# A change to a kernel

A Trainium2 kernel in Tile for eight cores. Each change is traced through the code before it is run; then its result is given, and at the end why.

## The inputs

From the reference program:

~~~python
kernel_name = 'mk_macaron_d1_jaxref_r8_ecfd3b'
~~~

The reference program's inputs, by name, type and shape, before any split over the cores:

~~~text
L0_attn_x: bfloat16 [8, 256, 128]
L0_attn_Wq: bfloat16 [512, 128]
L0_attn_Wk: bfloat16 [512, 128]
L0_attn_Wv: bfloat16 [1024, 128]
L0_attn_Wg: bfloat16 [1024, 128]
L0_attn_Wo: bfloat16 [128, 1024]
L0_attn_gn_weight: bfloat16 [1024]
L0_attn_gn_bias: bfloat16 [1024]
L0_ffn_ln1_g: bfloat16 [128]
L0_ffn_ln1_b: bfloat16 [128]
L0_ffn_w_qkv: bfloat16 [128, 384]
L0_ffn_b_qkv: bfloat16 [384]
L0_ffn_w_o: bfloat16 [128, 128]
L0_ffn_b_o: bfloat16 [128]
L0_ffn_ln2_g: bfloat16 [128]
L0_ffn_ln2_b: bfloat16 [128]
L0_ffn_gate_w: bfloat16 [128, 8]
L0_ffn_gate_b: bfloat16 [8]
L0_ffn_W1: bfloat16 [8, 128, 512]
L0_ffn_b1: bfloat16 [8, 512]
L0_ffn_W2: bfloat16 [8, 512, 128]
L0_ffn_b2: bfloat16 [8, 128]
~~~

## The kernel

This version passes the check below.

~~~python
import numpy as np
import ml_dtypes
import concourse.bass as bass
import concourse.tile as tile
from concourse import mybir
F32 = mybir.dt.float32
BF = mybir.dt.bfloat16
I32 = mybir.dt.int32
AF = mybir.ActivationFunctionType
ALU = mybir.AluOpType
AX = mybir.AxisListType
EPS = 1e-5
LIMIT = 60.0
SC = 8.0 ** -0.5
CF = 0.25
KB = 1.0 / (128.0 * CF)
MESH = ("core_a", "core_b", "hbm")
def input_shard_spec():
    return {"L0_attn_x": (MESH, None, None)}
def _tables():
    p = np.arange(128)
    t = np.arange(256, dtype=np.float64)
    inv = 1.0 / 10000.0 ** ((p % 32) * 2 / 64.0)
    ang = t[None, :] * inv[:, None]
    sgn = np.where(p % 64 < 32, -1.0, 1.0)[:, None]
    tab = np.zeros((128, 4, 2, 2, 256))
    for ot in range(4):
        h = ot * 2 + p // 64
        s = np.log2(1.0 - 2.0 ** (-5.0 - h))
        gq = 2.0 ** (t[None, :] * s[:, None]) / 8.0
        gk = 2.0 ** (-t[None, :] * s[:, None])
        tab[:, ot, 0, 0] = np.cos(ang) * gq
        tab[:, ot, 0, 1] = np.sin(ang) * gq * sgn
        tab[:, ot, 1, 0] = np.cos(ang) * gk
        tab[:, ot, 1, 1] = np.sin(ang) * gk * sgn
    return tab.reshape(128, -1).astype(np.float32).astype(ml_dtypes.bfloat16)
def kernel(tc, ins, outs):
    nc = tc.nc
    out = outs[0]
    I = {k.replace("L0_", ""): v for k, v in ins.items()}
    with tc.sbuf_pool(name="w", bufs=1) as W, tc.sbuf_pool(name="act", bufs=1) as P, \
            tc.sbuf_pool(name="rot", bufs=3) as R2, \
            tc.psum_pool(name="pa", bufs=2) as PA, tc.psum_pool(name="pb", bufs=4) as PB:
        cnt = [0]
        def pa(dt=F32):
            cnt[0] += 1
            return PA.tile([128, 1024], dt, tag="A", name=f"pa{cnt[0]}")
        def pb(dt=F32, n=512):
            cnt[0] += 1
            return PB.tile([128, n], dt, tag="B", name=f"pb{cnt[0]}")
        def sb(shape, dt, name):
            cnt[0] += 1
            return P.tile(shape, dt, name=f"{name}_{cnt[0]}")
        def wt(shape, dt, name):
            return W.tile(shape, dt, name=name)
        with tc.manual_schedule():
            body(nc, tc, I, W, R2, pa, pb, sb, wt)
            x3 = body.x3
            every = W.tile([128, 8, 256], BF, name="every")
            with tc.collective(replica_groups=[list(range(8))], shared_outs=[every[:]], sems=1) as cc:
                (recv,) = cc.sems
                cc.remote_dma_broadcast_einops(every[:], x3[:], remote_sem=recv, repeat="R p f -> S p R f")
                cc.wait_inc(recv, 16, acquire=[every[:]])
        ov = out[:, :, :].rearrange("r (p a) d -> p r a d", a=2)
        nc.sync.dma_start(out=ov, in_=every[:].rearrange("p r (a d) -> p r a d", a=2))
def body(nc, tc, I, W, R2, pa, pb, sb, wt):
    V, S, G, T = nc.vector, nc.scalar, nc.gpsimd, nc.tensor
    with tc.manual_schedule():
        S.preload_act_table_set("natural_log_exp_and_others")
        tab_d = nc.inline_tensor(_tables(), name="tab_d")
        x0 = wt([128, 2, 128], BF, "x0")
        nc.sync.dma_start(out=x0[:], in_=I["attn_x"][0].rearrange("(p a) d -> p a d", a=2))
        vb = wt([128, 8], BF, "vb")
        vg = wt([8, 2, 128], BF, "vg")
        def vload(eng, c0, name, n=1):
            eng.dma_start(out=vb[:, c0:c0 + n], in_=I[name].rearrange("(c p) -> p c", p=128),
                          allow_slow_non_contiguous=True)
        vload(nc.sync, 0, "ffn_ln1_g")
        vload(nc.sync, 1, "ffn_ln1_b")
        wqkv = wt([128, 384], BF, "wqkv")
        nc.sync.dma_start(out=wqkv[:], in_=I["ffn_w_qkv"][:, :])
        vload(nc.sync, 2, "ffn_b_qkv", 3)
        w1 = wt([128, 8, 512], BF, "w1")
        w2 = wt([128, 8, 4, 128], BF, "w2")
        def wload(dst, name, e, pat, **kw):
            nc.sync.dma_start(out=dst[:, e], in_=I[name][e].rearrange(pat, **kw))
        vload(nc.sync, 5, "ffn_ln2_g")
        vload(nc.sync, 6, "ffn_ln2_b")
        b1b = wt([128, 8, 512], BF, "b1b")
        def b1load(e):
            nc.sync.dma_start(out=b1b[:, e, :].rearrange("p e f -> p (e f)"),
                              in_=I["ffn_b1"][e].rearrange("e f -> (e f)").rearrange("(o n) -> o n", o=1)
                              .to_broadcast([128, 2048]))
        wload(w1, "ffn_W1", slice(0, 4), "e d f -> d e f")
        woTf = wt([128, 128], BF, "woTf")
        nc.sync.dma_start_transpose(out=woTf[:], in_=I["ffn_w_o"][:, :])
        wo_f = wt([128, 128], BF, "wo_f")
        nc.sync.dma_start(out=wo_f[:], in_=I["ffn_w_o"][:, :])
        vload(nc.sync, 7, "ffn_b_o")
        b1load(slice(0, 4))
        gw_b = wt([128, 8], BF, "gw_b")
        nc.sync.dma_start(out=gw_b[:], in_=I["ffn_gate_w"][:, :])
        gb_bc = wt([128, 8], BF, "gb_bc")
        nc.sync.dma_start(out=gb_bc[:], in_=I["ffn_gate_b"].rearrange("(o d) -> o d", o=1).to_broadcast([128, 8]))
        wload(w1, "ffn_W1", slice(4, 8), "e d f -> d e f")
        b2r = wt([8, 128], BF, "b2r")
        nc.sync.dma_start(out=b2r[:], in_=I["ffn_b2"][:, :])
        b1load(slice(4, 8))
        wload(w2, "ffn_W2", slice(0, 4), "e (p j) d -> p e j d", j=4)
        wload(w2, "ffn_W2", slice(4, 8), "e (p j) d -> p e j d", j=4)
        nv = wt([128, 8, 128], BF, "nv")
        nc.sync.dma_start(out=nv[:], in_=I["attn_Wv"].rearrange("(a p) i -> p a i", p=128))
        wqT = wt([128, 2, 2, 512], BF, "wqT")
        nc.sync.dma_start_transpose(out=wqT[:, 0, 0, :], in_=I["attn_Wq"][:, :])
        nc.sync.dma_start_transpose(out=wqT[:, 1, 0, :], in_=I["attn_Wk"][:, :])
        wgT = wt([128, 1024], BF, "wgT")
        nc.sync.dma_start_transpose(out=wgT[:], in_=I["attn_Wg"][:, :])
        tab = wt([128, 4, 2, 2, 256], BF, "tab")
        nc.sync.dma_start(out=tab[:].rearrange("p a b c t -> p (a b c t)"), in_=tab_d[:, :])
        woT = wt([128, 8, 128], BF, "woT")
        nc.sync.dma_start_transpose(out=woT[:], in_=I["attn_Wo"][:, :])
        nc.sync.dma_start(out=vg[:, 0, :], in_=I["attn_gn_weight"].rearrange("(a b) -> a b", b=128))
        nc.sync.dma_start(out=vg[:, 1, :], in_=I["attn_gn_bias"].rearrange("(a b) -> a b", b=128))
        ones = wt([128, 128], BF, "ones")
        m16 = wt([128, 16], BF, "m16")
        ident = wt([128, 128], BF, "ident")
        epsc = wt([128, 2], F32, "epsc")
        warm = wt([128, 512], BF, "warm")
        M16 = wt([128, 16, 128], BF, "M16")
        cen = wt([128, 128], BF, "cen")
        identf = wt([128, 128], F32, "identf")
        cmask = wt([128, 128], BF, "cmask")
        sel = wt([128, 8, 128], BF, "sel")
        ebig = wt([128, 8, 128], BF, "ebig")
        v9s = [wt([128, 2, 16, 9], BF, f"v9_{i}") for i in range(2)]
        safes = [wt([128, 2, 128], BF, f"safe{i}") for i in range(2)]
        V.memset(ones[:], 1.0)
        G.affine_select(out=m16[:], in_=ones[:, 0:16], pattern=[[-8, 16]], compare_op=ALU.is_ge, fill=0.0, base=0,
                        channel_multiplier=1)
        G.affine_select(out=m16[:], in_=m16[:], pattern=[[8, 16]], compare_op=ALU.is_ge, fill=0.0, base=7,
                        channel_multiplier=-1)
        G.affine_select(out=ident[:], in_=ones[:], pattern=[[-1, 128]], compare_op=ALU.is_equal, fill=0.0, base=0,
                        channel_multiplier=1)
        V.memset(epsc[:, 0:1], EPS)
        V.memset(epsc[:, 1:2], EPS * EPS)
        V.memset(warm[:], 0.0)
        for i in range(2):
            h8 = slice(8 * i, 8 * i + 8)
            V.tensor_copy(M16[:, h8, :], m16[:, h8].unsqueeze(2).to_broadcast([128, 8, 128]))
        def heat(n):
            wp = pb()
            for _ in range(n):
                T.matmul(wp[:], lhsT=warm[:, 0:128], rhs=warm[:], start=True, stop=True)
        heat(7)
        vc = wt([128, 7], F32, "vc")
        def col(i):
            return vc[:, i:i + 1]
        def early_pool():
            G.memset(v9s[0][:], 1.0)
            G.tensor_copy(identf[:], ident[:])
            G.tensor_scalar_add(cen[:], ident[:], -1.0 / 128)
            G.tensor_copy(vc[:, 5:7], vb[:, 5:7])
            G.tensor_scalar_mul(bkb[:], vb[:, 6:7], KB)
            G.tensor_scalar(LC[:], cen[:], col(5), bkb[:], ALU.mult, ALU.add)
            for i, c in enumerate((4, 6, 7)):
                G.tensor_copy(cb_[:, i, :], vb[:, c:c + 1].to_broadcast([128, 128]))
            G.memset(safes[0][:], 0.0)
        def gate_pool():
            G.tensor_scalar_mul(gwg[:], gw_b[:], col(5))
        def late_pool():
            G.memset(safes[1][:], 0.0)
            G.memset(v9s[1][:], 1.0)
            G.memset(ebig[:], 0.0)
            G.memset(ebig[:].rearrange("p h c -> p (h c)")[:, 0:1024:129], 1.0 / 128)
            G.affine_select(out=sel[:], in_=ones[:].unsqueeze(1).to_broadcast([128, 8, 128]),
                            pattern=[[-1, 8], [0, 128]], compare_op=ALU.is_equal, fill=0.0, base=0,
                            channel_multiplier=1)
            G.affine_select(out=cmask[:], in_=ones[:], pattern=[[1, 128]], compare_op=ALU.is_ge, fill=0.0, base=0,
                            channel_multiplier=-1)
        w1a = wt([128, 8, 512], BF, "w1a")
        LC = wt([128, 128], BF, "LC")
        bkb = wt([128, 1], F32, "bkb")
        gwg = wt([128, 8], F32, "gwg")
        bobs = wt([128, 264], F32, "bobs")
        bobc, bob, gbb = bobs[:, 0:128], bobs[:, 128:256], bobs[:, 256:264]
        woc = wt([128, 128], BF, "woc")
        cb_ = wt([128, 3, 128], BF, "colb")
        def prep_w1(e, eng=None):
            ps = pb()
            T.matmul(ps[:], lhsT=LC[:], rhs=w1[:, e, :], start=True, stop=True)
            V.scalar_tensor_tensor(w1a[:, e, :], b1b[:, e, :], KB, ps[:], ALU.mult, ALU.add)
        def prep_woc():
            ps = pb()
            T.matmul(ps[:, 0:128], lhsT=woTf[:], rhs=cen[:], start=True, stop=True)
            S.copy(woc[:], ps[:, 0:128])
        def prep_small():
            ps = pb()
            T.matmul(ps[:, 0:128], lhsT=cb_[:, 0, :], rhs=woc[:], start=True, stop=False)
            T.matmul(ps[:, 0:128], lhsT=cb_[:, 2, :], rhs=cen[:], start=False, stop=True)
            T.matmul(ps[:, 128:256], lhsT=cb_[:, 0, :], rhs=wo_f[:], start=True, stop=False)
            T.matmul(ps[:, 128:256], lhsT=cb_[:, 2, :], rhs=ident[:], start=False, stop=True)
            T.matmul(ps[:, 256:264], lhsT=cb_[:, 1, :], rhs=gw_b[:], start=True, stop=False)
            T.matmul(ps[:, 256:264], lhsT=ident[:], rhs=gb_bc[:], start=False, stop=True)
            V.tensor_copy(bobs[:], ps[:, 0:264])
        wvT = wt([128, 8, 128], BF, "wvT")
        wow = wt([128, 8, 128], BF, "wow")
        wob = wt([128, 8, 128], BF, "wob")
        gnc = wt([128, 2, 8], F32, "gnc")
        def prep_rot():
            for w in range(2):
                o = wqT[:, w, 0, :].rearrange("p (b s i) -> p b s i", s=2, i=32)
                r = wqT[:, w, 1, :].rearrange("p (b s i) -> p b s i", s=2, i=32)
                for s in range(2):
                    G.tensor_copy(r[:, :, s, :], o[:, :, 1 - s, :])
        def prep_wv(half):
            ps = pb()
            for h in range(4):
                T.matmul(ps[:, 128 * h:128 * h + 128], lhsT=nv[:, 4 * half + h, :], rhs=cen[:], start=True, stop=True)
            S.copy(wvT[:, 4 * half:4 * half + 4, :].rearrange("p a b -> p (a b)"), ps[:])
        def prep_wo():
            ps = pb(BF, 1024)
            for i in range(2):
                T.transpose(ps[:, 8 * i:8 * i + 8], vg[:, i, :], ident[0:8, 0:8])
            V.tensor_copy(gnc[:].rearrange("p a b -> p (a b)"), ps[:, 0:16])
            for dst, i in ((wow, 0), (wob, 1)):
                G.tensor_tensor(out=dst[:], in0=woT[:], in1=gnc[:, i, :].unsqueeze(2).to_broadcast([128, 8, 128]),
                                op=ALU.mult)
        def stats(xt, mv, a):
            st = sb([128, 6], F32, "st")
            V.bn_stats(out=st[:], in_=xt[:, a, :])
            V.bn_aggr(out=mv[:, a, :], in_=st[:])
        def rstd(dst, src, scale=1.0, bias=None):
            l = sb([128, src.shape[-1]], F32, "l")
            S.activation(l[:], src, AF.Ln, bias=epsc[:, 0:1] if bias is None else bias, scale=scale)
            S.activation(dst, l[:], AF.Exp, scale=-0.5)
        def ffn(xin, n, fills, last):
            fills = dict(fills)
            def fill(k):
                for f in fills.get(k, ()):
                    f()
            q_ = lambda a: slice(128 * a, 128 * a + 128)
            mv = sb([128, 2, 2], F32, "mv")
            r2 = sb([128, 2], F32, "r2")
            r1 = sb([128, 2], F32, "r1")
            h = sb([128, 2, 128], BF, "h")
            hT = sb([128, 256], BF, "hT")
            hp = [pb(BF, 1024) for _ in range(2)]
            qs = sb([128, 256], BF, "qs")
            kT = sb([128, 256], BF, "kT")
            q16 = sb([128, 2, 16, 128], BF, "q16")
            xp = sb([128, 2, 128], F32, "xp")
            v9 = v9s[n]
            if n == 1:
                heat(7)
            for a in range(2):
                stats(xin, mv, a)
                rstd(r2[:, a:a + 1], mv[:, a, 1:2], 1.0 + EPS, epsc[:, 1:2])
            rstd(r1[:], mv[:, :, 1])
            for a in range(2):
                V.tensor_scalar(h[:, a, :], xin[:, a, :], mv[:, a, 0:1], r2[:, a:a + 1], ALU.subtract, ALU.mult)
                T.transpose(hp[a][:, 0:128], h[:, a, :], ident[:])
            if n == 0:
                V.tensor_copy(vc[:, 0:5], vb[:, 0:5])
            def mask_q(a, g, eng=V):
                eng.tensor_tensor(out=q16[:, a, 4 * g:4 * g + 4, :], in0=M16[:, 4 * g:4 * g + 4, :],
                                  in1=qs[:, q_(a)].unsqueeze(1).to_broadcast([128, 4, 128]), op=ALU.mult)
            V.tensor_scalar(hT[:, q_(0)], hp[0][:, 0:128], col(0), col(1), ALU.mult, ALU.add)
            S.activation(hT[:, q_(1)], hp[1][:, 0:128], AF.Identity, bias=col(1), scale=col(0))
            qp = [pb(), pb()]
            kp = pa()
            vp = pa()
            for a in range(2):
                T.matmul(qp[a][:, 0:128], lhsT=wqkv[:, 0:128], rhs=hT[:, q_(a)], start=True, stop=True)
                T.matmul(kp[:, 512 * a:512 * a + 128], lhsT=wqkv[:, 128:256], rhs=hT[:, q_(a)], start=True, stop=True)
            for a in range(2):
                T.matmul(vp[:, 512 * a:512 * a + 128], lhsT=hT[:, q_(a)], rhs=wqkv[:, 256:384], start=True, stop=True)
            for a in range(2):
                V.tensor_scalar(xp[:, a, :], xin[:, a, :], mv[:, a, 0:1], r1[:, a:a + 1], ALU.subtract, ALU.mult)
                if a == 0:
                    V.tensor_scalar_add(qs[:, 0:128], qp[0][:, 0:128], col(2))
                    mask_q(0, 0)
                    mask_q(0, 1)
            S.copy(kT[:, 0:128], kp[:, 0:128])
            S.copy(kT[:, 128:256], kp[:, 512:640])
            S.activation(qs[:, 128:256], qp[1][:, 0:128], AF.Identity, bias=col(2))
            for a in range(2):
                S.copy(v9[:, a, :, 0:8], vp[:, 512 * a:512 * a + 128].rearrange("p (h d) -> p h d", d=8))
            fill(6)
            for g in range(4):
                mask_q(1, g, G)
            PT = sb([128, 2, 2, 16, 128], BF, "PT")
            on = sb([128, 2, 128], BF, "on")
            safe = safes[n]
            fl = sb([128, 1], I32, "fl")
            xpc = sb([128, 2, 128], F32, "xpc")
            bx = sb([128, 2, 128], F32, "bx")
            sps = {}
            def sc(c):
                a, hg, kt = c // 4, (c // 2) % 2, c % 2
                sps[c] = sp = pa()
                for i in range(2):
                    g = 2 * hg + i
                    T.matmul(sp[:, 512 * i:512 * i + 512], lhsT=kT[:, q_(kt)],
                             rhs=q16[:, a, 4 * g:4 * g + 4, :].rearrange("p h q -> p (h q)"), start=True, stop=True)
            def ex(c):
                a, hg, kt = c // 4, (c // 2) % 2, c % 2
                S.activation(PT[:, kt, a, 8 * hg:8 * hg + 8, :].rearrange("p h q -> p (h q)"), sps[c][:], AF.Exp,
                             scale=SC)
            avs = {}
            def av(a, hg):
                if hg == 0:
                    avs[a] = pb()
                v = avs[a][:, 0:144].rearrange("p (h c) -> p h c", c=9)
                for i in range(8 * hg, 8 * hg + 8):
                    for kt in range(2):
                        T.matmul(v[:, i, :], lhsT=PT[:, kt, a, i, :], rhs=v9[:, kt, i, :], start=(kt == 0),
                                 stop=(kt == 1))
            def avn(a, hg):
                v = avs[a][:, 0:144].rearrange("p (h c) -> p h c", c=9)
                hs = slice(8 * hg, 8 * hg + 8)
                rc = R2.tile([128, 8], F32, name="rcf")
                V.reciprocal(rc[:], v[:, hs, 8])
                V.tensor_tensor(out=on[:, a, 64 * hg:64 * hg + 64].rearrange("p (h c) -> p h c", c=8),
                                in0=v[:, hs, 0:8], in1=rc[:].unsqueeze(2).to_broadcast([128, 8, 8]), op=ALU.mult)
            def select(a, hs):
                V.copy_predicated(on[:, a, hs], fl[:, 0:1].to_broadcast([128, hs.stop - hs.start]), safe[:, a, hs])
            bd = {}
            def bound1():
                aq = sb([128, 2], F32, "aq")
                V.tensor_reduce(out=aq[:, 0:1], in_=qs[:], axis=AX.X, op=ALU.max, apply_absolute_value=True)
                V.tensor_reduce(out=aq[:, 1:2], in_=kT[:], axis=AX.X, op=ALU.max, apply_absolute_value=True)
                bd["pr"] = sb([128, 128], BF, "pr")
                V.tensor_scalar(bd["pr"][:], ones[:], aq[:, 0:1], aq[:, 1:2], ALU.mult, ALU.mult)
            def bound2():
                bp = pb()
                T.matmul(bp[:, 0:16], lhsT=bd["pr"][:], rhs=m16[:], start=True, stop=True)
                bm = sb([128, 1], F32, "bm")
                V.tensor_reduce(out=bm[:], in_=bp[:, 0:16], axis=AX.X, op=ALU.max)
                V.tensor_scalar(fl[:], bm[:], LIMIT / SC, None, ALU.is_gt)
            def fallback():
                rv = nc.values_load(fl[0:1, 0:1], min_val=0, max_val=1)
                with tc.If(rv != 0):
                    with tc.For_i(0, 16) as hd:
                        sp = pb()
                        tp = pb(BF, 1024)
                        for a in range(2):
                            T.matmul(sp[:, 0:256], lhsT=q16[:, a, bass.ds(hd, 1), :].rearrange("p h q -> p (h q)"),
                                     rhs=kT[:], start=True, stop=True)
                            nm = R2.tile([128, 1], F32, name="nm")
                            V.tensor_reduce(out=nm[:], in_=sp[:, 0:256], axis=AX.X, op=ALU.max, negate=True)
                            V.tensor_scalar_mul(nm[:], nm[:], SC)
                            pe = R2.tile([128, 256], BF, name="pe")
                            S.activation(pe[:], sp[:, 0:256], AF.Exp, bias=nm[:], scale=SC)
                            for kt in range(2):
                                T.transpose(tp[:, q_(kt)], pe[:, q_(kt)], ident[:])
                            pt = R2.tile([128, 256], BF, name="pts")
                            V.tensor_copy(pt[:], tp[:, 0:256])
                            avp = sp[:, 256:265]
                            for kt in range(2):
                                T.matmul(avp, lhsT=pt[:, q_(kt)],
                                         rhs=v9[:, kt, bass.ds(hd, 1), :].rearrange("p h c -> p (h c)"),
                                         start=(kt == 0), stop=(kt == 1))
                            rc = R2.tile([128, 1], F32, name="rc")
                            V.reciprocal(rc[:], sp[:, 264:265])
                            V.tensor_scalar_mul(safe[:, a, bass.ds(hd * 8, 8)], sp[:, 256:264], rc[:])
            oT = sb([128, 256], BF, "oT")
            yT, hf, hb = {}, {}, {}
            def o_T(a):
                op = pb(BF, 1024)
                T.transpose(op[:, 0:128], on[:, a, :], ident[:])
                V.tensor_copy(oT[:, q_(a)], op[:, 0:128])
            def y_0(a):
                yT[a] = pb()
                T.matmul(yT[a][:, 0:128], lhsT=xpc[:, a, :], rhs=identf[:], start=True, stop=False)
            def y_T(a):
                T.matmul(yT[a][:, 0:128], lhsT=woc[:], rhs=oT[:, q_(a)], start=False, stop=True)
            sy = {}
            def sq(a):
                sy[a] = sb([128, 128], BF, "sqy")
                S.activation(sy[a][:], yT[a][:, 0:128], AF.Square)
            def sumsq(a):
                T.matmul(yT[a][:, 128:256], lhsT=ones[:], rhs=sy[a][:], start=True, stop=True)
            rb = {}
            def rs(a):
                rb[a] = sb([128, 128], F32, "rb")
                rstd(rb[a][:], yT[a][:, 128:256], 1.0 / 128)
            def hh(a):
                hf[a] = sb([128, 128], F32, "hf")
                V.tensor_tensor(out=hf[a][:], in0=yT[a][:, 0:128], in1=rb[a][:], op=ALU.mult)
                hb[a] = sb([128, 128], BF, "hb")
                V.tensor_scalar_add(hb[a][:], hf[a][:], CF)
            lp, ew, acc = {}, {}, sb([128, 2, 128], F32, "acc")
            body.acc = acc
            def gate_mm(a):
                lp[a] = pb()
                T.matmul(lp[a][:, 256:264], lhsT=hf[a][:], rhs=gwg[:], start=True, stop=True)
            gt, ge = {}, {}
            def gate1(a):
                gt[a] = sb([128, 16], F32, "lg")
                V.tensor_tensor(out=gt[a][:, 0:8], in0=lp[a][:, 256:264], in1=gbb, op=ALU.add)
                V.max(out=gt[a][:, 8:16], in_=gt[a][:, 0:8])
                ge[a] = sb([128, 10], F32, "eg")
                V.tensor_scalar(ge[a][:], gt[a][:, 0:10], gt[a][:, 8:9], None, ALU.subtract)
            def gexp(a):
                S.activation(ge[a][:], ge[a][:], AF.Exp)
            def gate2(a):
                em = sb([128, 8], F32, "em")
                mk = sb([128, 8], F32, "mk")
                G.tensor_scalar(mk[:], gt[a][:, 0:8], gt[a][:, 9:10], None, ALU.is_ge)
                G.tensor_tensor(out=em[:], in0=mk[:], in1=ge[a][:, 0:8], op=ALU.mult)
                den = sb([128, 1], F32, "den")
                V.tensor_scalar(den[:], ge[a][:, 9:10], 2.0, 2.0, ALU.mult, ALU.add)
                rd = sb([128, 1], F32, "rd")
                V.reciprocal(rd[:], den[:])
                ew[a] = sb([128, 8], F32, "ew")
                V.tensor_scalar_mul(ew[a][:], em[:], rd[:])
            ewT = {}
            def base1(a):
                T.transpose(lp[a][0:8, 128:256], ew[a][:], identf[:])
                ewT[a] = sb([8, 128], BF, "ewT")
                V.tensor_scalar_mul(ewT[a][:], lp[a][0:8, 128:256], 2.0)
            def base2(a):
                T.matmul(lp[a][:, 0:128], lhsT=oT[:, q_(a)], rhs=wo_f[:], start=True, stop=False)
                T.matmul(lp[a][:, 0:128], lhsT=ewT[a][:], rhs=b2r[:], start=False, stop=True)
                V.scalar_tensor_tensor(acc[:, a, :], lp[a][:, 0:128], 0.5, bx[:, a, :], ALU.mult, ALU.add)
            up, hid, dn = {}, {}, {}
            def up_(a, u):
                up[a, u] = p = pa()
                for i in range(2):
                    for j in range(4):
                        T.matmul(p[:, 512 * i + 128 * j:512 * i + 128 * j + 128],
                                 lhsT=w1a[:, 2 * u + i, :].rearrange("p (c j) -> p j c", j=4)[:, j, :], rhs=hb[a][:],
                                 start=True, stop=True)
                hid[a, u] = R2.tile([128, 2, 512], BF, name="hid")
            def act(a, u, split=False):
                hflat = hid[a, u][:].rearrange("p e f -> p (e f)")
                if split:
                    S.activation(hid[a, u][:, 0, :], up[a, u][:, 0:512], AF.Relu)
                    V.tensor_scalar_max(hid[a, u][:, 1, :], up[a, u][:, 512:1024], 0.0)
                else:
                    S.activation(hflat, up[a, u][:], AF.Relu)
            def dn_(a, u):
                dn[a, u] = p = pb()
                for i in range(2):
                    for j in range(4):
                        T.matmul(p[:, q_(i)], lhsT=hid[a, u][:, i, 128 * j:128 * j + 128], rhs=w2[:, 2 * u + i, j, :],
                                 start=(j == 0), stop=(j == 3))
            res = acc if not last else wt([128, 256], BF, "mine")
            def comb(a, u):
                for i in range(2):
                    e = 2 * u + i
                    dst = acc[:, a, :]
                    if last and e == 7:
                        dst = res[:, q_(a)]
                    V.scalar_tensor_tensor(dst, dn[a, u][:, q_(i)], ew[a][:, e:e + 1], acc[:, a, :], ALU.mult, ALU.add)
            sc(0)
            ex(0)
            mask_q(0, 2)
            mask_q(0, 3)
            sc(1)
            ex(1)
            bound1()
            sc(2)
            ex(2)
            bound2()
            sc(3)
            ex(3)
            av(0, 0)
            avn(0, 0)
            sc(4)
            ex(4)
            fill(0)
            av(0, 1)
            avn(0, 1)
            sc(5)
            fill(1)
            for a in range(2):
                G.tensor_tensor(out=xpc[:, a, :], in0=xp[:, a, :], in1=bobc, op=ALU.add)
            fallback()
            select(0, slice(0, 128))
            o_T(0)
            ex(5)
            sc(6)
            y_0(0)
            y_T(0)
            fill(2)
            sq(0)
            ex(6)
            sumsq(0)
            sc(7)
            rs(0)
            ex(7)
            G.tensor_tensor(out=bx[:], in0=xp[:], in1=bob.unsqueeze(1).to_broadcast([128, 2, 128]), op=ALU.add)
            G.tensor_scalar_mul(bx[:], bx[:], 0.5)
            G.tensor_tensor(out=bx[:], in0=bx[:], in1=xin[:], op=ALU.add)
            if n == 1:
                heat(3)
            av(1, 0)
            avn(1, 0)
            select(1, slice(0, 64))
            y_0(1)
            hh(0)
            up_(0, 0)
            gate_mm(0)
            act(0, 0)
            gate1(0)
            gexp(0)
            fill(3)
            av(1, 1)
            avn(1, 1)
            select(1, slice(64, 128))
            up_(0, 1)
            gate2(0)
            act(0, 1)
            o_T(1)
            base1(0)
            dn_(0, 0)
            y_T(1)
            sq(1)
            base2(0)
            fill(5)
            up_(0, 2)
            act(0, 2)
            sumsq(1)
            dn_(0, 1)
            comb(0, 0)
            rs(1)
            hh(1)
            up_(0, 3)
            act(0, 3)
            gate_mm(1)
            gate1(1)
            gexp(1)
            dn_(0, 2)
            comb(0, 1)
            up_(1, 0)
            act(1, 0)
            gate2(1)
            dn_(0, 3)
            comb(0, 2)
            base1(1)
            up_(1, 1)
            act(1, 1)
            comb(0, 3)
            dn_(1, 0)
            base2(1)
            fill(4)
            up_(1, 2)
            act(1, 2)
            comb(1, 0)
            dn_(1, 1)
            up_(1, 3)
            act(1, 3)
            comb(1, 1)
            dn_(1, 2)
            fill(7)
            comb(1, 2)
            dn_(1, 3)
            comb(1, 3)
            return res
        rt = {}
        def ret_st(x1, a):
            if not rt:
                rt["h"] = sb([128, 2, 128], BF, "rh")
                rt["hT"] = sb([128, 256], BF, "rhT")
                rt["mv"] = sb([128, 2, 2], F32, "rmv")
                rt["rr"] = sb([128, 2], F32, "rrr")
            stats(x1, rt["mv"], a)
        def ret_ln1(a):
            rstd(rt["rr"][:, a:a + 1], rt["mv"][:, a, 1:2])
        def ret_ln2(x1, a):
            h, hT, mv, rr = rt["h"], rt["hT"], rt["mv"], rt["rr"]
            hp = pb(BF, 1024)
            V.tensor_scalar(h[:, a, :], x1[:, a, :], mv[:, a, 0:1], rr[:, a:a + 1], ALU.subtract, ALU.mult)
            T.transpose(hp[:, 0:128], h[:, a, :], ident[:])
            V.tensor_copy(hT[:, a:256:2], hp[:, 0:128])
        def retention(x1):
            heat(6)
            ret_st(x1, 1)
            ret_ln1(1)
            ret_ln2(x1, 1)
            hT = rt["hT"]
            qk = sb([128, 4, 2, 256], BF, "qk")
            vt = sb([128, 2, 8, 128], BF, "vt")
            sg = sb([128, 8, 256], BF, "sg")
            ST = sb([128, 8, 3, 128], BF, "ST")
            sqo = sb([128, 8, 256], BF, "sqo")
            og = sb([128, 8, 256], BF, "og")
            u = sb([128, 8, 256], BF, "u")
            tmps, rps, sps = {}, {}, {}
            def rotm(ot, w):
                rps[ot, w] = ps = pb()
                for c in range(2):
                    T.matmul(ps[:, 256 * c:256 * c + 256], lhsT=wqT[:, w, c, 128 * ot:128 * ot + 128], rhs=hT[:],
                             start=True, stop=True)
            def rotv(ot, w):
                if w == 0:
                    tmps[ot] = R2.tile([128, 2, 2, 256], BF, name="rtmp")
                V.tensor_tensor(out=tmps[ot][:, w], in0=rps[ot, w][:].rearrange("p (c t) -> p c t", c=2),
                                in1=tab[:, ot, w], op=ALU.mult)
            def rota(ot, eng=G):
                eng.tensor_tensor(out=qk[:, ot], in0=tmps[ot][:, :, 0, :], in1=tmps[ot][:, :, 1, :], op=ALU.add)
            def gate(i):
                ps = pb()
                for k in range(2):
                    T.matmul(ps[:, 256 * k:256 * k + 256], lhsT=wgT[:, 256 * i + 128 * k:256 * i + 128 * k + 128],
                             rhs=hT[:], start=True, stop=True)
                S.activation(sg[:, 2 * i:2 * i + 2, :].rearrange("p a t -> p (a t)"), ps[:], AF.Silu)
            def val(c, a):
                ps = pb()
                T.matmul(ps[:], lhsT=hT[:, 128 * a:128 * a + 128],
                         rhs=wvT[:, 4 * c:4 * c + 4, :].rearrange("p a b -> p (a b)"), start=True, stop=True)
                S.copy(vt[:, a, 4 * c:4 * c + 4, :].rearrange("p a b -> p (a b)"), ps[:])
            def score(ot):
                ps = pa()
                for i in range(2):
                    rs_ = slice(64 * i, 64 * i + 64)
                    T.matmul(ps[:, 512 * i:512 * i + 256], lhsT=qk[rs_, ot, 1, 0:128], rhs=qk[rs_, ot, 0, :],
                             start=True, stop=True)
                for i in range(2):
                    rs_ = slice(64 * i, 64 * i + 64)
                    T.matmul(ps[:, 512 * i + 256:512 * i + 384], lhsT=qk[rs_, ot, 1, 128:256],
                             rhs=qk[rs_, ot, 0, 128:256], start=True, stop=True)
                sps[ot] = ps[:].rearrange("p (h b t) -> p h b t", h=2, b=4)
            def mask(ot):
                p4 = sps[ot]
                V.tensor_tensor(out=ST[:, 2 * ot:2 * ot + 2, 0:3:2, :], in0=p4[:, :, 0:3:2, :],
                                in1=cmask[:].unsqueeze(1).unsqueeze(1).to_broadcast([128, 2, 2, 128]), op=ALU.mult)
                S.copy(ST[:, 2 * ot:2 * ot + 2, 1, :], p4[:, :, 1, :])
            ops = {}
            def outp(ot):
                ps = pb()
                for i in range(2):
                    hd = 2 * ot + i
                    T.matmul(ps[:, 256 * i:256 * i + 256], lhsT=vt[:, 0, hd, :],
                             rhs=ST[:, hd, 0:2, :].rearrange("p a t -> p (a t)"), start=True, stop=True)
                    T.matmul(ps[:, 256 * i + 128:256 * i + 256], lhsT=vt[:, 1, hd, :], rhs=ST[:, hd, 2, :],
                             start=False, stop=True, skip_group_check=True)
                ops[ot] = ps
            def square(ot):
                ps = ops[ot]
                S.activation(sqo[:, 2 * ot:2 * ot + 2, :].rearrange("p a t -> p (a t)"), ps[:], AF.Square)
                V.tensor_tensor(out=og[:, 2 * ot:2 * ot + 2, :].rearrange("p a t -> p (a t)"), in0=ps[:],
                                in1=sg[:, 2 * ot:2 * ot + 2, :].rearrange("p a t -> p (a t)"), op=ALU.mult)
            pvs, r8s, prs = {}, {}, {}
            def var(half, first, last):
                if first:
                    pvs[half] = pb()
                for hd in range(4 * half + (0 if first else 2), 4 * half + (4 if last else 2)):
                    T.matmul(pvs[half][:, 0:256], lhsT=ebig[:, hd, :], rhs=sqo[:, hd, :], start=(hd == 4 * half),
                             stop=(hd == 4 * half + 3))
            def rnorm(half):
                lv = sb([128, 256], F32, "lv")
                S.activation(lv[:], pvs[half][:, 0:256], AF.Ln, bias=epsc[:, 0:1])
                r8s[half] = r8 = sb([128, 256], BF, "r8")
                S.activation(r8[:], lv[:], AF.Exp, scale=-0.5)
            def bcast(half):
                prs[half] = pr = pa()
                for k in range(4):
                    T.matmul(pr[:, 256 * k:256 * k + 256], lhsT=sel[:, 4 * half + k, :], rhs=r8s[half][:], start=True,
                             stop=True)
            def unorm(half):
                pr = prs[half]
                for k in range(2):
                    hs = slice(4 * half + 2 * k, 4 * half + 2 * k + 2)
                    V.tensor_tensor(out=u[:, hs, :].rearrange("p a t -> p (a t)"),
                                    in0=og[:, hs, :].rearrange("p a t -> p (a t)"),
                                    in1=pr[:, 512 * k:512 * k + 512], op=ALU.mult)
            yp = [None, None]
            def proj(a, srcs, wts, heads, last=False):
                if yp[a] is None:
                    yp[a] = pb()
                    fst = True
                else:
                    fst = False
                for hd in heads:
                    T.matmul(yp[a][:, 0:128], lhsT=srcs[:, hd, a:256:2], rhs=wts[:, hd, :], start=fst,
                             stop=last and hd == heads[-1])
                    fst = False
            S.preload_act_table_set("silu_and_others")
            rotm(0, 0)
            rotm(0, 1)
            gate(0)
            rotv(0, 0)
            rotv(0, 1)
            rota(0)
            rotm(1, 0)
            rotm(1, 1)
            gate(1)
            gate(2)
            rotv(1, 0)
            rotv(1, 1)
            rota(1)
            rotm(2, 0)
            rotm(2, 1)
            score(0)
            gate(3)
            val(0, 0)
            rotv(2, 0)
            mask(0)
            rotv(2, 1)
            rota(2)
            val(0, 1)
            S.preload_act_table_set("natural_log_exp_and_others")
            score(1)
            mask(1)
            outp(0)
            rotm(3, 0)
            rotm(3, 1)
            rotv(3, 0)
            rotv(3, 1)
            rota(3)
            square(0)
            val(1, 0)
            val(1, 1)
            outp(1)
            score(2)
            mask(2)
            square(1)
            outp(2)
            var(0, True, True)
            rnorm(0)
            score(3)
            mask(3)
            square(2)
            proj(0, sg, wob, range(8))
            bcast(0)
            unorm(0)
            outp(3)
            square(3)
            proj(1, sg, wob, range(8))
            var(1, True, True)
            rnorm(1)
            for a in range(2):
                proj(a, u, wow, range(0, 4))
            bcast(1)
            unorm(1)
            x2 = sb([128, 2, 128], F32, "x2")
            for a in range(2):
                proj(a, u, wow, range(4, 8), True)
                V.tensor_add(x2[:, a, :], yp[a][:, 0:128], x1[:, a, :])
            return x2
        early_pool()
        W1_ = lambda *es: [(lambda e=e: prep_w1(e)) for e in es]
        f1 = {
            6: [prep_woc],
            0: W1_(0, 1),
            1: W1_(2) + [prep_small],
            2: W1_(3, 4) + [gate_pool],
            3: W1_(5, 6),
            5: W1_(7) + [late_pool, prep_rot],
            4: [prep_wo, lambda: ret_st(body.acc, 0)],
            7: [lambda: ret_ln1(0), lambda: prep_wv(0), lambda: prep_wv(1), lambda: ret_ln2(body.acc, 0)],
        }
        x1 = ffn(x0, 0, f1, False)
        x2 = retention(x1)
        body.x3 = ffn(x2, 1, {}, True)
~~~

## The check

Each version is built for the chip and then run in the instruction-level simulator with its race detector on. The run must end, and the outputs must be finite and agree with the reference within bounds. A version can fail by a data race, a semaphore race, a deadlock, NaN or inf, wrong values, a read of memory that it has not written, or a refusal by the build. The simulator fills memory that was never written with NaN and refuses most reads of bytes that still belong to an earlier tile. Tile gives a tile its slot at its first write; tiles of one tag take their slots in the order in which the code first writes them, while other ready work may be reordered; a deadlock over slots is found when the kernel is built.

## Change 1, to the kernel above

~~~diff
--- before.py
+++ after.py
@@ -185,7 +185,7 @@
         bobc, bob, gbb = bobs[:, 0:128], bobs[:, 128:256], bobs[:, 256:264]
         woc = wt([128, 128], BF, "woc")
         cb_ = wt([128, 3, 128], BF, "colb")
-        def prep_w1(e, eng=None):
+        def prep_w1(e):
             ps = pb()
             T.matmul(ps[:], lhsT=LC[:], rhs=w1[:, e, :], start=True, stop=True)
             V.scalar_tensor_tensor(w1a[:, e, :], b1b[:, e, :], KB, ps[:], ALU.mult, ALU.add)
@@ -272,6 +272,7 @@
             for a in range(2):
                 T.matmul(qp[a][:, 0:128], lhsT=wqkv[:, 0:128], rhs=hT[:, q_(a)], start=True, stop=True)
                 T.matmul(kp[:, 512 * a:512 * a + 128], lhsT=wqkv[:, 128:256], rhs=hT[:, q_(a)], start=True, stop=True)
+            heat(3)
             for a in range(2):
                 T.matmul(vp[:, 512 * a:512 * a + 128], lhsT=hT[:, q_(a)], rhs=wqkv[:, 256:384], start=True, stop=True)
             for a in range(2):
@@ -285,7 +286,6 @@
             S.activation(qs[:, 128:256], qp[1][:, 0:128], AF.Identity, bias=col(2))
             for a in range(2):
                 S.copy(v9[:, a, :, 0:8], vp[:, 512 * a:512 * a + 128].rearrange("p (h d) -> p h d", d=8))
-            fill(6)
             for g in range(4):
                 mask_q(1, g, G)
             PT = sb([128, 2, 2, 16, 128], BF, "PT")
@@ -374,10 +374,12 @@
                 T.matmul(yT[a][:, 0:128], lhsT=xpc[:, a, :], rhs=identf[:], start=True, stop=False)
             def y_T(a):
                 T.matmul(yT[a][:, 0:128], lhsT=woc[:], rhs=oT[:, q_(a)], start=False, stop=True)
-            sy = {}
+            sy, ys = {}, {}
             def sq(a):
                 sy[a] = sb([128, 128], BF, "sqy")
-                S.activation(sy[a][:], yT[a][:, 0:128], AF.Square)
+                ys[a] = sb([128, 128], F32, "ys")
+                V.tensor_copy(ys[a][:], yT[a][:, 0:128])
+                V.tensor_tensor(out=sy[a][:], in0=ys[a][:], in1=ys[a][:], op=ALU.mult)
             def sumsq(a):
                 T.matmul(yT[a][:, 128:256], lhsT=ones[:], rhs=sy[a][:], start=True, stop=True)
             rb = {}
@@ -386,7 +388,7 @@
                 rstd(rb[a][:], yT[a][:, 128:256], 1.0 / 128)
             def hh(a):
                 hf[a] = sb([128, 128], F32, "hf")
-                V.tensor_tensor(out=hf[a][:], in0=yT[a][:, 0:128], in1=rb[a][:], op=ALU.mult)
+                V.tensor_tensor(out=hf[a][:], in0=ys[a][:], in1=rb[a][:], op=ALU.mult)
                 hb[a] = sb([128, 128], BF, "hb")
                 V.tensor_scalar_add(hb[a][:], hf[a][:], CF)
             lp, ew, acc = {}, {}, sb([128, 2, 128], F32, "acc")
@@ -459,6 +461,7 @@
             mask_q(0, 3)
             sc(1)
             ex(1)
+            fill(6)
             bound1()
             sc(2)
             ex(2)
@@ -470,36 +473,34 @@
             sc(4)
             ex(4)
             fill(0)
+            sc(5)
+            ex(5)
             av(0, 1)
             avn(0, 1)
-            sc(5)
+            sc(6)
+            ex(6)
             fill(1)
             for a in range(2):
                 G.tensor_tensor(out=xpc[:, a, :], in0=xp[:, a, :], in1=bobc, op=ALU.add)
+            sc(7)
             fallback()
             select(0, slice(0, 128))
             o_T(0)
-            ex(5)
-            sc(6)
             y_0(0)
             y_T(0)
+            sq(0)
+            sumsq(0)
             fill(2)
-            sq(0)
-            ex(6)
-            sumsq(0)
-            sc(7)
             rs(0)
             ex(7)
             G.tensor_tensor(out=bx[:], in0=xp[:], in1=bob.unsqueeze(1).to_broadcast([128, 2, 128]), op=ALU.add)
             G.tensor_scalar_mul(bx[:], bx[:], 0.5)
             G.tensor_tensor(out=bx[:], in0=bx[:], in1=xin[:], op=ALU.add)
-            if n == 1:
-                heat(3)
+            hh(0)
             av(1, 0)
             avn(1, 0)
             select(1, slice(0, 64))
             y_0(1)
-            hh(0)
             up_(0, 0)
             gate_mm(0)
             act(0, 0)
@@ -510,44 +511,44 @@
             avn(1, 1)
             select(1, slice(64, 128))
             up_(0, 1)
-            gate2(0)
             act(0, 1)
             o_T(1)
-            base1(0)
-            dn_(0, 0)
             y_T(1)
             sq(1)
-            base2(0)
+            sumsq(1)
+            gate2(0)
+            dn_(0, 0)
             fill(5)
             up_(0, 2)
             act(0, 2)
-            sumsq(1)
+            rs(1)
+            base1(0)
+            hh(1)
             dn_(0, 1)
-            comb(0, 0)
-            rs(1)
-            hh(1)
             up_(0, 3)
             act(0, 3)
+            base2(0)
+            up_(1, 0)
             gate_mm(1)
+            act(1, 0)
+            comb(0, 0)
             gate1(1)
             gexp(1)
             dn_(0, 2)
+            gate2(1)
             comb(0, 1)
-            up_(1, 0)
-            act(1, 0)
-            gate2(1)
-            dn_(0, 3)
-            comb(0, 2)
-            base1(1)
             up_(1, 1)
             act(1, 1)
-            comb(0, 3)
+            dn_(0, 3)
+            base1(1)
+            comb(0, 2)
             dn_(1, 0)
             base2(1)
-            fill(4)
+            comb(0, 3)
             up_(1, 2)
             act(1, 2)
             comb(1, 0)
+            fill(4)
             dn_(1, 1)
             up_(1, 3)
             act(1, 3)
@@ -743,11 +744,11 @@
         early_pool()
         W1_ = lambda *es: [(lambda e=e: prep_w1(e)) for e in es]
         f1 = {
-            6: [prep_woc],
-            0: W1_(0, 1),
-            1: W1_(2) + [prep_small],
-            2: W1_(3, 4) + [gate_pool],
-            3: W1_(5, 6),
+            6: [prep_woc] + W1_(0, 1),
+            0: [prep_small, gate_pool],
+            1: W1_(2),
+            2: W1_(3, 4, 5),
+            3: W1_(6),
             5: W1_(7) + [late_pool, prep_rot],
             4: [prep_wo, lambda: ret_st(body.acc, 0)],
             7: [lambda: ret_ln1(0), lambda: prep_wv(0), lambda: prep_wv(1), lambda: ret_ln2(body.acc, 0)],
~~~

### Trace

1. The hunks, in order.
 - `prep_w1` loses its `eng=None` parameter.
 - `heat(3)` goes between the q/k and v projections: one more tag-B tile (PSUM, 4 slots of one bank).
 - `fill(6)` moves from before `mask_q(1, g, G)` to after `ex(1)`.
 - `sq` now copies `yT[a][:, 0:128]` to a new SBUF tile `ys[a]` and squares it on VectorE; before, ScalarE squared the PSUM.
 - `hh` reads `ys[a]` instead of `yT[a]`.
 - Attention: `sc(5)`, `ex(5)`, `sc(6)`, `ex(6)`, `sc(7)` move ahead of `fallback()`; `sq`/`sumsq` precede `fill(2)`; `hh(0)` moves up; the second layer's `heat(3)` goes.
 - Expert part: `gate2`, `base1`, `base2`, `rs(1)`, `hh(1)`, `up_(1, 0)`, `comb`, `fill(4)` are reordered (tags A with 2 slots, B with 4, `hid` with 3).
 - `f1`: `prep_w1(0)`, `(1)` go to fill 6; `prep_small`, `gate_pool` to fill 0; the others shift.

2. Parameter. The only caller is `lambda e=e: prep_w1(e)`, with one argument. Closed.

3. New `heat(3)`: is there a B slot? `hp[0]` and `hp[1]` are last read by the two `hT` writes, which stand earlier. At the heat, `qp[0]`, `qp[1]` and the heat tile are live: 3 of 4. Its operand `warm` was written by `V.memset(warm[:], 0.0)`. In the second layer the projection tiles `yp` have been read by `V.tensor_add(x2...)`. `kp` and `vp` are tag A, 2 of 2, and are read by the `S.copy` lines before `sc(0)`. Closed.

4. `sq`. `ys[a]` is fp32 [128,128] in SBUF; `V.tensor_copy` has one PSUM source, and the following `tensor_tensor` has both inputs at the same SBUF address, so one start quadrant, and a BF output in SBUF. No reduction runs in low precision. VectorE to VectorE through `ys`: is the read ordered after the write? The Trainium skill's Vector engine page says the drain does not make a same-engine read-after-write safe, so a semaphore is needed; Tile tracks this RAW by tile access and emits the wait. `tc.manual_schedule()` fixes order here, and nothing in the kernel writes its own waits for its many VectorE chains, so synchronisation remains Tile's.

5. `sumsq(a)` writes `yT[a][:, 128:256]` with `start=True` in the same bank as columns 0:128. By the Trainium skill's PSUM page this clears bits over the bank, not data, and `y_T(a)` with `stop=True` has already ended that sum. The bank read by `V.tensor_copy` precedes the matmul through `sy[a]`, which depends on `ys[a]`; no collision. `hh` reads `ys[a]`, written in `sq(a)`, and `sq(0)`, `sq(1)` precede `hh(0)`, `hh(1)`. The last read of `yT[a]` is now in `rs(a)`. The values are the same fp32 numbers. Closed.

6. SBUF growth: each `sb` call has its own name, so `ys` adds 512 × 2 × 2 = 2048 bytes a partition. Is the total near the limit? Sum, at 32-byte rounding. Pool `w`: 80,096 (six 8,192 tiles would be too many; the five are `w1`, `w2`, `b1b`, `tab`, `w1a` = 40,960; `M16`, `wqT`, `every` 12,288; nine 2,048 tiles less `wgT` counted with them, `nv`, `wgT`, `woT`, `sel`, `ebig`, `wvT`, `wow`, `wob`, are eight = 16,384; the rest 10,464). Each ffn: `PT` 16,384, `q16` 8,192, the rest 12,960, so 37,536 plus 1,024 of `ys`; two make 77,120. Retention: 36,032. Pool `rot`: (2048 + 2048 + 512 + 512 + 3 × 32) × 3 = 15,648. Total 208,896 against about 212,800: about 3,900 bytes remain. It fits, with a few small constants still affordable.

7. Fill dependencies, n = 0. `prep_woc` after `ex(1)` writes `woc`; `prep_small` in `fill(0)` reads it along with `cb_` (from `early_pool`), `gw_b` and `gb_bc` (DMAs). `bobc` is first read by `xpc` after `fill(1)`; `gbb` by `gate1(0)`. `gwg` is written in `fill(0)`, read by `gate_mm(0)`. For `w1a`: experts 0,1 in fill 6, 2 in fill 1, 3,4,5 in fill 2, 6 in fill 3, 7 in fill 5. `up_(0, 0)` needs 0,1; `up_(0, 1)` needs 2,3; `up_(0, 2)` needs 4,5; `up_(0, 3)` needs 6,7 and follows `fill(5)`. All eight are written, each before its read.

8. Scores, tag A. Each `sc(c)` through 6 is followed by its `ex(c)`. `sc(7)` is live across `fallback()` alone, where `sc(5)` was before; the fallback uses only tag B. `ex(7)` precedes `up_(0, 0)`. `av(0, 1)` needs chunks 2,3; `av(1, 0)` 4,5; `av(1, 1)` 6,7; all exponentials are earlier. `q16` group 1 of a=0 comes from `mask_q(0, 2)`, `(0, 3)` before `sc(2)`; the a=1 groups are written before `sc(4)`. Closed.

9. Tag B up to the experts, counting tiles with a later access at each first write. Fill 6: one at a time, plus none. `bound2`: 1. `avs[0]` live with `prep_small`: 2. It dies at `avn(0, 1)`; `fill(1)`: 1; fallback `sp`, `tp`: 2. `o_T(0)`: 1. `yT[0]` with `fill(2)`: 2. After `rs(0)` it is free. `avs[1]` 1, `yT[1]` 2, `lp[0]` 3, `prep_w1(6)` 4. That is full but not over, and the last is read at once by VectorE.

10. Tag B in the experts. After `avn(1, 1)`: `yT[1]`, `lp[0]`, `op` = 3. `dn[0,0]`: with `yT[1]`, `lp[0]` = 3. `fill(5)` `prep_w1(7)`: `yT[1]`, `lp[0]`, `dn[0,0]` and itself = 4. Does its release depend on anything later? Its only reader is the `scalar_tensor_tensor` straight after it. A strict rotation would hand `dn[0,0]` the slot of `yT[1]`, but Tile allocates from free slots, so that order is no obstacle. `rs(1)` frees `yT[1]`; `dn[0,1]`: `lp[0]`, `dn[0,0]` = 3. `base2(0)` frees `lp[0]`; `lp[1]`: 3. `comb(0, 0)` frees one; `dn[0,2]`: 3. `comb(0, 1)`; `dn[0,3]`: 3. `comb(0, 2)`; `dn[1,0]`: `lp[1]`, `dn[0,3]` = 3. `base2(1)`, `comb(0, 3)`, `comb(1, 0)` empty it before `fill(4)`. `fill(7)` holds `dn[1,2]` plus one or so. No cycle.

11. `hid`, 3 slots: at `act(1, 0)` live are (0,2), (0,3), (1,0) = 3; `dn_(0, 2)` frees one; at `act(1, 1)` (0,3), (1,0), (1,1) = 3; then `dn_(0, 3)`, `dn_(1, 0)` free two before `act(1, 2)`. Tag A has each `up_` read by its `act` with at most two open. Closed.

12. Values in the tail. `base2(0)` writes `acc[:, 0]` before `comb(0, 0)`; `ew[0]` comes from `gate2(0)` before `base1(0)`. `hh(1)` precedes `up_(1, 0)` and `gate_mm(1)`. `gate2(1)` follows `gexp(1)`, `base2(1)` precedes `comb(1, 0)`. `ret_st(body.acc, 0)` in `fill(4)` follows `comb(0, 3)`. `bx` is written before `base2(0)`.

13. Forecast: no fault found. The riskiest new access is `prep_w1(7)` with four B tiles live; its immediate VectorE evacuation closes it. The remaining doubt is the SBUF margin of about 4 KiB. A pass is expected.

Verdict before the run: it passes the check (chance of passing: 90 in 100).

### Result

The version passed the check.

## Why change 1 passed

A near version read memory that it had not written, or went out of bounds:

~~~text
concourse.bass_interp.WorkerFailure: Worker process crashed during simulation: 1 (exit code 1), 2 (exit code 1), 3 (exit code 1), 4 (exit code 1), 5 (exit code 1), 6 (exit code 1), 7 (exit code 1), 8 (exit code 1)
Worker 1 raised RuntimeError: Attempt to read data for sbuf tensor gwg_194 (id: 42) accessed memory that's uninitialized
(The other workers' errors are in this exception's `raised`, and on stderr.)
~~~

From that version to this one:

~~~diff
--- before.py
+++ after.py
@@ -746,8 +746,8 @@
         f1 = {
             6: [prep_woc] + W1_(0, 1),
-            0: [prep_small],
+            0: [prep_small, gate_pool],
             1: W1_(2),
             2: W1_(3, 4, 5),
-            3: [gate_pool] + W1_(6),
+            3: W1_(6),
             5: W1_(7) + [late_pool, prep_rot],
             4: [prep_wo, lambda: ret_st(body.acc, 0)],
~~~

The order could most easily have broken at the gate weights. `gate_mm(0)` multiplies by `rhs=gwg[:]`, and the one writer of `gwg` is `G.tensor_scalar_mul(gwg[:], gw_b[:], col(5))` in `gate_pool`. In the changed body the calls run `fill(0)`, then later `up_(0, 0)`, `gate_mm(0)`, `act(0, 0)`, `gate1(0)`, `gexp(0)`, `fill(3)`. The passing line `0: [prep_small, gate_pool],` puts the write ahead of the read, and Tile orders the two. Its inputs exist by then in code order: `gw_b` by DMA, and `col(5)` from `G.tensor_copy(vc[:, 5:7], vb[:, 5:7])` in `early_pool`.

The near version had `3: [gate_pool] + W1_(6)`, so the matmul came first in the code. Its message names the tensor, `gwg_194`, as uninitialized; the reader is not named, but only the matmul in `gate_mm` reads `gwg`, and the first layer's `gate_mm(0)` is the one call of it that stood ahead of `fill(3)`. The kernel before the change had `gate_pool` in fill 2, also ahead of `gate_mm(0)`.

The deciding rule comes from the code and the message: a read has a data dependency only on a write that stands earlier in the code, and a matmul's read of an `rhs` not yet written is refused. The second layer passes `{}` and reads `gwg` from the first.

On a chip. No chip run of this version is shown, and a pass in the simulator leaves that open.

The trace in hindsight. Step 7 decided it: "`gwg` is written in `fill(0)`, read by `gate_mm(0)`" is the exact order that the near version breaks. It did not spell out that `gate_pool` itself needs `gw_b` and `col(5)`; both are written earlier. The recount of step 6 agrees: 80,096 + 77,120 + 36,032 + 15,648 = 208,896, leaving about 3,900 bytes. The slot counts of steps 9 to 11 also hold. Step 1 has two slips that touch no conclusion: `sc(5)` already stood ahead of `fallback()`, as step 8 itself says, and of the `prep_w1` calls it covers with "the others shift" only expert 5 changes its fill number. Step 4 rested on a guess about what `tc.manual_schedule()` fixes, which nothing printed defines. The pass settles the SBUF margin and the slot doubt over `prep_w1(7)` for the build. Step 13 ranked that tile as riskiest; the run shown points to `gwg`.

To carry over. When preparation calls are moved between numbered fill points and the body around those points is reordered too, place each writer of a prepared tile and the first reader of what it writes in the resulting call order, and check that the writer comes first.
